# A change to a kernel

A Trainium2 kernel in Tile for eight cores. Each change is traced through the code before it is run; then its result is given, and at the end why.

## The inputs

From the reference program:

~~~python
kernel_name = 'mk_adj_preln_d2_adj_r2_cf1188'
~~~

The reference program's inputs, by name, type and shape, before any split over the cores:

~~~text
x: bfloat16 [2048, 512]
adj: bfloat16 [2048, 2048]
L1_gnn_W: bfloat16 [8, 512, 64]
L1_gnn_a1: bfloat16 [8, 64]
L1_gnn_a2: bfloat16 [8, 64]
L1_gnn_W1: bfloat16 [256, 512]
L1_gnn_b1: bfloat16 [256]
L1_gnn_W2: bfloat16 [128, 256]
L1_gnn_b2: bfloat16 [128]
L1_gnn_W3: bfloat16 [256, 128]
L1_gnn_b3: bfloat16 [256]
L1_gnn_W4: bfloat16 [512, 256]
L1_gnn_b4: bfloat16 [512]
~~~

## The kernel

This version passes the check below.

~~~python
import contextlib
from concourse.libnrt import PhysicalAddress, get_dma_mask_from_physical, logical_to_physical_core_id
from concourse import mybir
import concourse.bass as bass
BF = mybir.dt.bfloat16
F32 = mybir.dt.float32
ALU = mybir.AluOpType
AF = mybir.ActivationFunctionType
AX = mybir.AxisListType
GROUPS = [list(range(8))]
K1 = 8
K2 = 12
P1 = 7
BIG = 1e30
NWARM = 18
def input_shard_spec():
    return {}
def kernel(tc, ins, outs):
    nc = tc.nc
    V, A, P, T = nc.vector, nc.scalar, nc.gpsimd, nc.tensor
    x, adj = ins["x"], ins["adj"]
    out = outs[0]
    A.preload_act_table_set("natural_log_exp_and_others")
    def gather(dst, src, i):
        inc = cc.remote_dma_broadcast_einops(dst, src, remote_sem=cc.sems[i], repeat="R p f -> S p R f")
        cc.wait_inc(cc.sems[i], inc, acquire=[dst])
    with contextlib.ExitStack() as es:
        sb = es.enter_context(tc.sbuf_pool(name="sb", bufs=1))
        pt = es.enter_context(tc.psum_pool(name="pt", bufs=2))
        pm = es.enter_context(tc.psum_pool(name="pm", bufs=3))
        pa = es.enter_context(tc.psum_pool(name="pa", bufs=2))
        po = es.enter_context(tc.psum_pool(name="po", bufs=1))
        ident = sb.tile([128, 128], BF, name="ident")
        onesf = sb.tile([128, 128], BF, name="onesf")
        P.memset(onesf[:], 1.0)
        P.affine_select(ident[:], onesf[:], pattern=[[-1, 128]], compare_op=ALU.is_equal, fill=0.0,
                        base=0, channel_multiplier=1)
        stat = sb.tile([128, 8, 4], F32, name="stat")
        zf0 = sb.tile([128, 4096], BF, name="zf0")
        zf1 = sb.tile([128, 4096], BF, name="zf1")
        zf0c = [zf0[:, c * 2048:(c + 1) * 2048].rearrange("p (r f) -> p r f", r=8) for c in range(2)]
        dall = sb.tile([128, 8, 32], F32, name="dall")
        wst = [sb.tile([128, 8, 3, 2, 66], BF, name=f"wst{j}") for j in range(4)]
        cl = sb.tile([128, 8, 128], BF, name="cl")
        P.memset(cl[:], 0.0)
        P.memset(cl[32:33], 1.0)
        fin = [zf0[:].rearrange("p (r f) -> p r f", r=8), zf1[:].rearrange("p (r f) -> p r f", r=8)]
        cc = es.enter_context(tc.collective(replica_groups=GROUPS, sems=12,
                                            shared_outs=[stat[:], zf0[:], zf1[:], dall[:], cl[:], *(w[:] for w in wst)]))
        ET = mybir.EngineType
        es.enter_context(tc.manual_schedule(engines={ET.PE, ET.Activation, ET.DVE, ET.Pool}))
        zeros = sb.tile([128, 512], BF, name="zeros")
        V.memset(zeros[:], 0.0)
        epst = sb.tile([128, 1], F32, name="epst")
        V.memset(epst[:], 1e-5)
        rr = sb.tile([128, 8, 256], BF, name="rr")
        P.memset(rr[:], 0.0)
        P.tensor_scalar(rr[0:8], ident[0:8, 0:8].unsqueeze(2).to_broadcast([8, 8, 256]), -1.0, None, op0=ALU.mult)
        l0_cm = tc.sbuf_pool(name="l0", bufs=1)
        l0 = l0_cm.__enter__()
        row0 = nc.sync.partition_id() * 256
        arow = l0.tile([128, 2, 2048], BF, name="arow")
        acol = l0.tile([128, 16, 256], BF, name="acol")
        xo = sb.tile([128, 2, 512], BF, name="xo")
        xf = l0.tile([128, 16, 512], BF, name="xf")
        nc.sync.dma_start(out=xo[:], in_=x[bass.ds(row0, 256), :].rearrange("(t p) f -> p t f", p=128))
        for q in range(4):
            nc.sync.dma_start(out=arow[:, :, q * 512:(q + 1) * 512],
                              in_=adj[bass.ds(row0, 256), q * 512:(q + 1) * 512].rearrange("(t p) m -> p t m", p=128))
        for q in range(4):
            nc.sync.dma_start(out=acol[:, q * 4:(q + 1) * 4, :],
                              in_=adj[q * 512:(q + 1) * 512, bass.ds(row0, 256)].rearrange("(k p) n -> p k n", p=128))
        def load_x(lo, hi):
            nc.sync.dma_start(out=xf[:, lo:hi, :], in_=x[lo * 128:hi * 128, :].rearrange("(k p) f -> p k f", p=128))
        load_x(0, 4)
        load_x(4, 7)
        o1p = po.tile([128, 2, 256], F32, name="o1p", tag="o1p")
        def warm(n):
            for _ in range(n):
                T.matmul(o1p[:].rearrange("p a n -> p (a n)"), lhsT=zeros[:, 0:128], rhs=zeros[:], start=True, stop=False, skip_group_check=True)
        warm(8)
        st = sb.tile([128, 2, 6], F32, name="st")
        mv = sb.tile([128, 2, 2], F32, name="mv")
        for t in range(2):
            V.bn_stats(st[:, t, :], xo[:, t, :])
            V.bn_aggr(mv[:, t, :], st[:, t, :])
        vare = sb.tile([128, 2], F32, name="vare")
        nmean = sb.tile([128, 2], F32, name="nmean")
        V.tensor_scalar(vare[:], mv[:, :, 1], 1e-5, None, op0=ALU.add)
        sqv = sb.tile([128, 2], F32, name="sqv")
        V.tensor_scalar(nmean[:], mv[:, :, 0], -1.0, None, op0=ALU.mult)
        rsum = sb.tile([128, 2, 5], F32, name="rsum")
        V.memset(rsum[:, :, 4:5], 1.0)
        junk = l0.tile([128, 2, 512], BF, name="junk")
        at = sb.tile([128, 16, 256], BF, name="at")
        sp = l0.tile([128, 16, 256], BF, name="sp")
        rs = sb.tile([128, 2], F32, name="rs")
        tps = []
        degp = pm.tile([128, 2], F32, name="degp", tag="mm")
        T.matmul(degp[:], lhsT=zeros[:, 0:128], rhs=zeros[:, 0:2], start=True, stop=False, skip_group_check=True)
        def sum_cols(q):
            for k in range(q * 4, q * 4 + 4):
                for t in range(2):
                    T.matmul(degp[:, t:t + 1], lhsT=acol[:, k, t * 128:(t + 1) * 128], rhs=onesf[:, 0:1], start=False,
                             stop=k == 15, skip_group_check=True)
        def sum_rows(q):
            A.activation(junk[:, 0, :], arow[:, 0, q * 512:(q + 1) * 512], AF.Copy, scale=0.5, accum_out=rsum[:, 0, q:q + 1])
            V.tensor_scalar(junk[:, 1, :], arow[:, 1, q * 512:(q + 1) * 512], 0.5, 0.0, op0=ALU.mult, op1=ALU.add,
                            accum_out=rsum[:, 1, q:q + 1])
        def turn(q):
            tps.append(pt.tile([128, 4, 256], BF, name="tp", tag="tp"))
            for kk in range(4):
                for t in range(2):
                    k = q * 4 + kk
                    T.transpose(tps[q][:, kk, t * 128:(t + 1) * 128], arow[:, t, k * 128:(k + 1) * 128], ident[:])
        def keep(eng, q):
            (eng.copy if eng is A else eng.tensor_copy)(at[:, q * 4:(q + 1) * 4, :], tps[q][:])
        def add_s(q):
            V.tensor_tensor(sp[:, q * 4:(q + 1) * 4, :], at[:, q * 4:(q + 1) * 4, :], acol[:, q * 4:(q + 1) * 4, :], op=ALU.add)
        sum_rows(0)
        turn(0)
        keep(A, 0)
        sum_rows(1)
        turn(1)
        keep(V, 1)
        sum_rows(2)
        sum_rows(3)
        turn(2)
        sum_cols(0)
        sum_cols(1)
        turn(3)
        sum_cols(2)
        sum_cols(3)
        keep(A, 2)
        V.tensor_reduce(rs[:], rsum[:], axis=AX.X, op=ALU.add)
        A.activation(sqv[:], vare[:], AF.Ln)
        A.activation(sqv[:], sqv[:], AF.Exp, scale=0.5)
        keep(V, 3)
        add_s(0)
        warm(NWARM)
        deg = sb.tile([128, 2], F32, name="deg")
        qq_ = sb.tile([128, 2], F32, name="qq_")
        pay = sb.tile([128, 2, 2], F32, name="pay")
        dinv = sb.tile([128, 2], F32, name="dinv")
        dhal = sb.tile([128, 2], F32, name="dhal")
        V.scalar_tensor_tensor(deg[:], degp[:], 0.5, rs[:], op0=ALU.mult, op1=ALU.add)
        V.scalar_tensor_tensor(qq_[:], deg[:], 1e-30, vare[:], op0=ALU.max, op1=ALU.mult)
        add_s(1)
        A.activation(qq_[:], qq_[:], AF.Ln)
        A.activation(qq_[:], qq_[:], AF.Exp, scale=-0.5)
        V.scalar_tensor_tensor(pay[:, :, 0], deg[:], 0.0, qq_[:], op0=ALU.is_gt, op1=ALU.mult)
        V.tensor_mul(pay[:, :, 1], nmean[:], pay[:, :, 0])
        gather(stat[:], pay[:].rearrange("p t c -> p (t c)"), 0)
        for k in (7, 10, 13):
            V.tensor_copy(xf[:, k, 0:1], pay[:, 0, 0:1])
        add_s(2)
        load_x(7, 10)
        load_x(10, 13)
        load_x(13, 16)
        wsb = sb.tile([128, 4, 8, 64], BF, name="wsb")
        ab = sb.tile([128, 2, 512], BF, name="ab")
        w1 = sb.tile([128, 2, 512], BF, name="w1")
        w2 = sb.tile([128, 256], BF, name="w2")
        w3 = sb.tile([128, 2, 128], BF, name="w3")
        w4 = sb.tile([128, 4, 256], BF, name="w4")
        bb = sb.tile([128, 8], BF, name="bb")
        b4 = sb.tile([128, 512], BF, name="b4")
        for tl in (wsb[:, 0, 0, 0:1], wsb[:, 1, 0, 0:1], wsb[:, 2, 0, 0:1], wsb[:, 3, 0, 0:1], ab[:, 0, 0:1], ab[:, 1, 0:1],
                   w2[:, 0:1], w3[:, 0, 0:1]):
            P.tensor_copy(tl, pay[:, 0, 0:1])
        for kt in range(4):
            nc.sync.dma_start(out=wsb[:, kt], in_=ins["L1_gnn_W"][:, kt * 128:(kt + 1) * 128, :].rearrange("h p d -> p h d"))
        nc.sync.dma_start(out=ab[:, 0, :], in_=ins["L1_gnn_a1"][:, :].flatten().partition_broadcast(128))
        nc.sync.dma_start(out=ab[:, 1, :], in_=ins["L1_gnn_a2"][:, :].flatten().partition_broadcast(128))
        nc.sync.dma_start(out=w2[:], in_=ins["L1_gnn_W2"][:, :])
        nc.sync.dma_start(out=w3[:], in_=ins["L1_gnn_W3"][:, :].rearrange("(t p) f -> p t f", p=128))
        g = l0.tile([128, 16, 512], BF, name="g")
        for k in range(16):
            sc, bi = stat[:, k // 2, (k % 2) * 2:(k % 2) * 2 + 1], stat[:, k // 2, (k % 2) * 2 + 1:(k % 2) * 2 + 2]
            if k in (1, 3, 6, 8, 10, 12, 14):
                A.activation(g[:, k, :], xf[:, k, :], AF.Relu, bias=bi, scale=sc)
                continue
            eng = P if k == 15 else V
            eng.tensor_scalar(g[:, k, :], xf[:, k, :], sc, bi, op0=ALU.mult, op1=ALU.add)
            if k in (0, 2, 15):
                eng.tensor_scalar(g[:, k, :], g[:, k, :], 0.0, None, op0=ALU.max)
            elif k in (5, 9, 13):
                two = g[:, 4:6, :] if k == 5 else g[:, k - 2:k + 1:2, :]
                V.tensor_scalar(two, two, 0.0, None, op0=ALU.max)
            if k == 2:
                add_s(3)
        go = l0.tile([128, 2, 512], BF, name="go")
        V.tensor_mul(dinv[:], sqv[:], pay[:, :, 0])
        V.tensor_scalar(dhal[:], dinv[:], 0.5, None, op0=ALU.mult)
        for t in range(2):
            V.tensor_scalar(go[:, t, :], xo[:, t, :], pay[:, t, 0:1], pay[:, t, 1:2], op0=ALU.mult, op1=ALU.add)
            V.tensor_scalar(go[:, t, :], go[:, t, :], 0.0, dinv[:, t:t + 1], op0=ALU.max, op1=ALU.mult)
        wa = sb.tile([128, 4, 2, 8], BF, name="wa")
        wt = l0.tile([128, 4, 2, 8, 64], BF, name="wt")
        waf = sb.tile([128, 4, 2, 8], F32, name="waf")
        wrep = sb.tile([128, 4, 8, 128], BF, name="wrep")
        def make_wa(i, cs):
            for c in cs:
                (P if i else V).tensor_tensor(wt[:, c, i], wsb[:, c], ab[:, i, :].rearrange("p (h d) -> p h d", h=8), op=ALU.mult)
                V.tensor_reduce(waf[:, c, i, :], wt[:, c, i], axis=AX.X, op=ALU.add)
        zo = [l0.tile([128, 512], BF, name=f"zo{t}") for t in range(2)]
        zps = [pm.tile([128, 512], F32, name="zp", tag="mm") for t in range(2)]
        for t, k in [(t, k) for k in range(8) for t in range(2)] + [(t, k) for t in range(2) for k in range(8, 16)]:
            T.matmul(zps[t][:], lhsT=sp[:, k, t * 128:(t + 1) * 128], rhs=g[:, k, :], start=k == 0, stop=k == 15)
        for t in range(2):
            V.scalar_tensor_tensor(zo[t][:], zps[t][:], dhal[:, t:t + 1], go[:, t, :], op0=ALU.mult, op1=ALU.add)
            if t == 0:
                for c in range(2):
                    gather(zf0c[c], zo[0][:, c * 256:c * 256 + 256], 1 if c == 0 else 10)
            else:
                gather(fin[1], zo[1][:], 2)
                for tl in (w1[:, 0, 0:1], w4[:, 0, 0:1], bb[:, 0:1], bb[:, 2:3], bb[:, 3:4], b4[:, 0:1]):
                    P.tensor_copy(tl, zo[1][:, 0:1])
                nc.sync.dma_start(out=w1[:], in_=ins["L1_gnn_W1"][:, :].rearrange("(t p) f -> p t f", p=128))
                nc.sync.dma_start(out=b4[:], in_=ins["L1_gnn_b4"][:].partition_broadcast(128))
                nc.sync.dma_start(out=w4[:], in_=ins["L1_gnn_W4"][:, :].rearrange("(t p) f -> p t f", p=128))
                nc.sync.dma_start(out=bb[:, 0:2], in_=ins["L1_gnn_b1"][:].rearrange("(t p) -> p t", p=128))
                nc.sync.dma_start(out=bb[:, 2:3], in_=ins["L1_gnn_b2"][:].rearrange("(t p) -> p t", p=128))
                nc.sync.dma_start(out=bb[:, 3:5], in_=ins["L1_gnn_b3"][:].rearrange("(t p) -> p t", p=128))
            make_wa(0, (2 * t, 2 * t + 1))
        mask = sb.tile([128, 16, 256], BF, name="mask")
        mbias = sb.tile([128, 16 - K2, 256], BF, name="mbias")
        atg = at[:].rearrange("p (r t) n -> p t r n", t=2)
        V.tensor_copy(wa[:, :, 0], waf[:, :, 0])
        make_wa(1, range(4))
        P.tensor_copy(wrep[:], wa[:, :, 0, :].unsqueeze(3).to_broadcast([128, 4, 8, 128]))
        V.tensor_copy(wa[:, :, 1], waf[:, :, 1])
        P.tensor_scalar(mbias[:], atg[:, 1, K2 - 8:8], 0.0, -BIG, op0=ALU.is_le, op1=ALU.mult)
        P.tensor_scalar(mask[:].rearrange("p (t r) n -> p t r n", t=2), atg, 0.0, None, op0=ALU.is_gt)
        bf32 = sb.tile([128, 5], F32, name="bf32")
        w1t = sb.tile([128, 4, 256], BF, name="w1t")
        w2t = sb.tile([128, 2, 128], BF, name="w2t")
        w3t = sb.tile([128, 256], BF, name="w3t")
        w4t = sb.tile([128, 2, 512], BF, name="w4t")
        tp = pt.tile([128, 4, 128], BF, name="tp2", tag="tp")
        for c in range(2):
            T.transpose(tp[:, c, :], w2[:, c * 128:(c + 1) * 128], ident[:])
            T.transpose(tp[:, 2 + c, :], w3[:, c, :], ident[:])
        A.copy(w2t[:], tp[:, 0:2, :])
        A.copy(w3t[:], tp[:, 2:4, :].rearrange("p a b -> p (a b)"))
        st2 = sb.tile([128, 2, 6], F32, name="st2")
        mv2 = sb.tile([128, 2, 2], F32, name="mv2")
        rs2 = sb.tile([128, 2], F32, name="rs2")
        nb2 = sb.tile([128, 2], F32, name="nb2")
        h2 = sb.tile([128, 2, 512], BF, name="h2")
        h2t = sb.tile([128, 4, 256], BF, name="h2t")
        yps = [pm.tile([128, 512], F32, name="yp", tag="mm") for t in range(2)]
        for t in range(2):
            T.matmul(yps[t][:], lhsT=ident[:], rhs=xo[:, t, :], start=True, stop=False, skip_group_check=True)
        for c in range(2):
            for t in range(2):
                for r in range(8):
                    T.matmul(yps[t][:, c * 256:c * 256 + 256], lhsT=at[:, r * 2, t * 128:(t + 1) * 128], rhs=zf0c[c][:, r, :],
                             start=False, stop=False, skip_group_check=True)
        for t in range(2):
            for r in range(8):
                T.matmul(yps[t][:], lhsT=at[:, r * 2 + 1, t * 128:(t + 1) * 128], rhs=fin[1][:, r, :],
                         start=False, stop=r == 7, skip_group_check=True)
        l0_cm.__exit__(None, None, None)
        at_cm = tc.sbuf_pool(name="att", bufs=1)
        ap_ = at_cm.__enter__()
        wk_cm = tc.sbuf_pool(name="wk", bufs=2)
        wk = wk_cm.__enter__()
        dpt = pm.tile([128, 160], F32, name="dp", tag="mm")
        dp = dpt[:, 0:32].rearrange("p (t h) -> p t h", t=2)
        dtp = dpt[0:8, 32:160]
        rps, wps = {}, {}
        def make_d(t):
            for c in range(4):
                T.matmul(dp[:, t, :], lhsT=h2t[:, c, t * 128:(t + 1) * 128], rhs=wa[:, c].rearrange("p a h -> p (a h)"), start=c == 0, stop=c == 3)
        def make_r(j, ts=(0, 1)):
            if 0 in ts:
                rps[j] = pa.tile([128, 2, 256], F32, name="rp", tag="acc")
            n = slice(ts[0] * 128, ts[-1] * 128 + 128)
            for b in range(2):
                for c in range(4):
                    T.matmul(rps[j][:, b, n], lhsT=wrep[:, c, 2 * j + b, :], rhs=h2t[:, c, n], start=c == 0, stop=c == 3)
        def make_w(g, t):
            if t == 0:
                wps[g] = (pm if g else pt).tile([128, 2, 2, 2, 64], F32, name="wp", tag="mm" if g else "tp")
            for j in range(2):
                for c in range(4):
                    T.matmul(wps[g][:, j, t].rearrange("p a d -> p (a d)"), lhsT=h2t[:, c, t * 128:(t + 1) * 128],
                             rhs=wsb[:, c, g * 4 + j * 2:g * 4 + j * 2 + 2].rearrange("p h d -> p (h d)"), start=c == 0, stop=c == 3)
        def ln_stats(t):
            V.bn_stats(st2[:, t, :], yps[t][:])
            V.bn_aggr(mv2[:, t, :], st2[:, t, :])
            A.activation(rs2[:, t:t + 1], mv2[:, t, 1:2], AF.Ln, bias=epst[:, 0:1])
            A.activation(rs2[:, t:t + 1], rs2[:, t:t + 1], AF.Exp, scale=-0.5)
        def ln_rows(t):
            V.scalar_tensor_tensor(nb2[:, t:t + 1], mv2[:, t, 0:1], -1.0, rs2[:, t:t + 1], op0=ALU.mult, op1=ALU.mult)
            A.activation(h2[:, t, :], yps[t][:], AF.Relu, bias=nb2[:, t:t + 1], scale=rs2[:, t:t + 1])
        def ln_turn(t):
            hp = pt.tile([128, 4, 128], BF, name="tph", tag="tp")
            for c in range(4):
                T.transpose(hp[:, c, :], h2[:, t, c * 128:(c + 1) * 128], ident[:])
            V.tensor_copy(h2t[:, :, t * 128:(t + 1) * 128], hp[:])
        w1p = pa.tile([128, 4, 256], BF, name="w1p", tag="acc")
        w4p = pa.tile([128, 2, 512], BF, name="w4p", tag="acc")
        for c in range(4):
            for t in range(2):
                T.transpose(w1p[:, c, t * 128:(t + 1) * 128], w1[:, t, c * 128:(c + 1) * 128], ident[:])
        ln_stats(0)
        ln_rows(0)
        A.copy(w1t[:], w1p[:])
        V.bn_stats(st2[:, 1, :], yps[1][:])
        V.bn_aggr(mv2[:, 1, :], st2[:, 1, :])
        ln_turn(0)
        A.activation(rs2[:, 1:2], mv2[:, 1, 1:2], AF.Ln, bias=epst[:, 0:1])
        A.activation(rs2[:, 1:2], rs2[:, 1:2], AF.Exp, scale=-0.5)
        ln_rows(1)
        for c in range(2):
            for t in range(4):
                T.transpose(w4p[:, c, t * 128:(t + 1) * 128], w4[:, t, c * 128:(c + 1) * 128], ident[:])
        A.copy(w4t[:], w4p[:])
        make_d(0)
        make_w(0, 0)
        make_r(0, (0,))
        warm(4)
        ln_turn(1)
        make_d(1)
        for c in range(4):
            T.matmul(dtp, lhsT=wa[:, c, 1, :], rhs=h2t[:, c, 128:256], start=c == 0, stop=c == 3)
        clo = sb.tile([8, 128], BF, name="clo")
        dso = sb.tile([128, 2, 16], F32, name="dso")
        vo = sb.tile([128, 2, 8], F32, name="vo")
        co = sb.tile([128, 8], F32, name="co")
        rb = ap_.tile([128, 8, 256], BF, name="rb")
        c2 = ap_.tile([128, 16, 8, 2], BF, name="c2")
        negc = ap_.tile([128, 16, 8], F32, name="negc")
        who = ap_.tile([128, 4, 3, 2, 66], BF, name="who")
        def exp_r(j):
            A.activation(rb[:, 2 * j:2 * j + 2, :], rps[j][:], AF.Exp, scale=-0.8)
            V.tensor_copy(rr[32:33, 2 * j:2 * j + 2, :], rb[32:33, 2 * j:2 * j + 2, :])
        def send_w(j):
            vj = vo[:, :, j * 2:j * 2 + 2].unsqueeze(3)
            V.tensor_tensor(who[:, j, 0:2, :, 0:64], wps[j // 2][:, j % 2], vj.to_broadcast([128, 2, 2, 64]), op=ALU.mult)
            V.tensor_tensor(who[:, j, 2], who[:, j, 1], co[:, j * 2:j * 2 + 2].unsqueeze(2).to_broadcast([128, 2, 66]), op=ALU.mult)
            gather(wst[j][:].rearrange("p r t h d -> p r (t h d)"), who[:, j].rearrange("p t h d -> p (t h d)"), 4 + j)
        V.tensor_copy(dso[:], dp)
        gather(dall[:], dso[:].rearrange("p t h -> p (t h)"), 3)
        V.tensor_scalar(vo[:], dso[:, :, 8:16], 60.0, -60.0, op0=ALU.min, op1=ALU.max)
        A.activation(vo[:], vo[:], AF.Exp, scale=0.2)
        A.activation(clo[:], dtp, AF.Exp, scale=0.8)
        gather(cl[0:8], clo[:], 11)
        A.activation(co[:], dso[:, 1, 8:16], AF.Exp, scale=0.8)
        for j in range(4):
            V.tensor_copy(who[:, j, 0:2, :, 64:66], vo[:, :, j * 2:j * 2 + 2].unsqueeze(3).to_broadcast([128, 2, 2, 2]))
        make_r(0, (1,))
        make_w(0, 1)
        send_w(0)
        exp_r(0)
        for t in range(2):
            A.activation(c2[:, t * 8:t * 8 + 8], dall[:, :, t * 16 + 8:t * 16 + 16].unsqueeze(3).to_broadcast([128, 8, 8, 2]), AF.Exp, scale=0.8)
        V.tensor_scalar(negc[:], c2[:, :, :, 0], -1.0, None, op0=ALU.mult)
        make_r(1)
        make_w(1, 0)
        make_w(1, 1)
        for t in range(2):
            T.matmul(yps[t][:], lhsT=ident[:], rhs=b4[:], start=False, stop=True, skip_group_check=True)
        enct = ap_.tile([128, 4, 256], BF, name="enct")
        accs, ens = {}, {}
        def head(h):
            j, b = h // 2, h % 2
            four = "p k (n two) -> p k n two"
            xd = wk.tile([128, K1, 256], BF, name="xd")
            xa = wk.tile([128, K2 - K1, 256], BF, name="xa")
            qd = wk.tile([128, P1, 256], BF, name="qd", bufs=4)
            qp = wk.tile([128, K2 - P1, 256], BF, name="qp", bufs=4)
            qa = wk.tile([128, 16 - K2, 256], BF, name="qa", bufs=4)
            V.tensor_tensor(xd[:].rearrange(four, two=2),
                            rb[:, h, :].unsqueeze(1).to_broadcast([128, K1, 256]).rearrange(four, two=2),
                            c2[:, 0:K1, h, :].unsqueeze(2).to_broadcast([128, K1, 128, 2]), op=ALU.max)
            if h < 2:
                send_w(h + 1)
            V.tensor_tensor(qd[:], xd[:, 0:P1], mask[:, 0:P1], op=ALU.mult)
            for k in range(K1, K2):
                A.activation(xa[:, k - K1, :], rb[:, h, :], AF.Relu, bias=negc[:, k, h:h + 1])
            P.tensor_tensor(qp[:, 0:K1 - P1], xd[:, P1:K1], mask[:, P1:K1], op=ALU.mult)
            P.tensor_tensor(qp[:, K1 - P1:K2 - P1], xa[:], mask[:, K1:K2], op=ALU.mult)
            for k in range(K2, 16, 2):
                gp = pt.tile([128, 2, 256], F32, name="gp", tag="tp")
                T.matmul(gp[:].rearrange("p a n -> p (a n)"), lhsT=ident[:], rhs=mbias[:, k - K2:k - K2 + 2].rearrange("p a n -> p (a n)"),
                         start=True, stop=False, skip_group_check=True)
                for i in range(2):
                    T.matmul(gp[:, i, :], lhsT=cl[:, k + i - 8, :], rhs=rr[:, h, :], start=False, stop=True, skip_group_check=True)
                A.activation(qa[:, k - K2:k - K2 + 2, :], gp[:], AF.Relu)
            def mm():
                if b == 0:
                    accs[j] = pa.tile([128, 2, 2, 65], F32, name="acc", tag="acc")
                    T.matmul(accs[j][:].rearrange("p a t d -> p (a t d)"), lhsT=zeros[:, 0:128], rhs=zeros[:, 0:260], start=True, stop=False, skip_group_check=True)
                acc = accs[j]
                for t in range(2):
                    ns = slice(t * 128, (t + 1) * 128)
                    for k in range(K1, 16):
                        T.matmul(acc[:, b, t, :], lhsT=mask[:, k, ns], rhs=wst[j][:, k % 8, 2, b, 0:65],
                                 start=False, stop=False, skip_group_check=True)
                for k in [*range(P1), *range(K2, 16), *range(P1, K2)]:
                    q, i = (qd, k) if k < P1 else (qp, k - P1) if k < K2 else (qa, k - K2)
                    for t in range(2):
                        ns = slice(t * 128, (t + 1) * 128)
                        T.matmul(acc[:, b, t, :], lhsT=q[:, i, ns], rhs=wst[j][:, k % 8, k // 8, b, 0:65],
                                 start=False, stop=k == K2 - 1, skip_group_check=True)
            return mm
        zzs, ees, ens, tps = {}, {}, {}, {}
        def norm_a(j):
            acc = accs[j]
            rd = wk.tile([128, 2, 2], F32, name="rd")
            zz = zzs[j] = wk.tile([128, 2, 2, 64], F32, name="zz")
            ee = ees[j] = wk.tile([128, 2, 2, 64], F32, name="ee")
            V.reciprocal(rd[:], acc[:, :, :, 64])
            V.tensor_tensor(zz[:].rearrange("p t a d -> p a t d"), acc[:, :, :, 0:64], rd[:].unsqueeze(3).to_broadcast([128, 2, 2, 64]), op=ALU.mult)
            V.tensor_scalar(ee[:], zz[:], 0.0, None, op0=ALU.min)
        def norm_b(j):
            A.activation(ees[j][:], ees[j][:], AF.Exp)
        def norm_c(j):
            en = ens[j] = wk.tile([128, 2, 2, 64], BF, name="en")
            V.scalar_tensor_tensor(en[:], ees[j][:], -1.0, zzs[j][:], op0=ALU.add, op1=ALU.max)
        def norm_d(j):
            tp = tps[j] = pm.tile([128, 256], BF, name="tpe", tag="mm")
            for t in range(2):
                T.transpose(tp[:, t * 128:(t + 1) * 128], ens[j][:, t].rearrange("p a d -> p (a d)"), ident[:])
        def norm_e(j):
            A.copy(enct[:, j, :], tps[j][:])
        def norm_f(j):
            for o in range(2):
                T.matmul(o1p[:, o, :], lhsT=w1t[:, j, o * 128:(o + 1) * 128], rhs=enct[:, j, :], start=False, stop=j == 3, skip_group_check=True)
        mms = {}
        for h in range(8):
            if h >= 5 and h % 2:
                norm_b((h - 5) // 2)
            if h >= 6 and h % 2 == 0:
                norm_e((h - 6) // 2)
            mms[h] = head(h)
            if h == 0:
                exp_r(1)
                make_r(2)
                V.tensor_copy(bf32[:], bb[:, 0:5])
            elif h == 1:
                exp_r(2)
                make_r(3)
                send_w(3)
            elif h == 2:
                exp_r(3)
            if h >= 4 and h % 2 == 0:
                norm_a((h - 4) // 2)
            if h >= 2:
                mms[h - 2]()
            if h >= 5 and h % 2:
                norm_c((h - 5) // 2)
                norm_d((h - 5) // 2)
            if h >= 6 and h % 2 == 0:
                norm_f((h - 6) // 2)
        norm_e(1)
        mms[6]()
        norm_a(2)
        norm_b(2)
        norm_c(2)
        norm_f(1)
        norm_d(2)
        mms[7]()
        norm_e(2)
        norm_f(2)
        norm_a(3)
        norm_b(3)
        norm_c(3)
        norm_d(3)
        norm_e(3)
        norm_f(3)
        o1 = ap_.tile([128, 2, 256], BF, name="o1")
        o2 = ap_.tile([128, 256], BF, name="o2")
        o3 = ap_.tile([128, 2, 256], BF, name="o3")
        A.activation(o1[:, 0, :], o1p[:, 0, :], AF.Relu, bias=bf32[:, 0:1])
        V.tensor_scalar(o1[:, 1, :], o1p[:, 1, :], bf32[:, 1:2], 0.0, op0=ALU.add, op1=ALU.max)
        mp = pm.tile([128, 256], F32, name="mp", tag="mm")
        for c in range(2):
            T.matmul(mp[:], lhsT=w2t[:, c, :], rhs=o1[:, c, :], start=c == 0, stop=c == 1)
        A.activation(o2[:, 0:128], mp[:, 0:128], AF.Relu, bias=bf32[:, 2:3])
        V.tensor_scalar(o2[:, 128:256], mp[:, 128:256], bf32[:, 2:3], 0.0, op0=ALU.add, op1=ALU.max)
        for o in range(2):
            mp = pt.tile([128, 256], F32, name="mp", tag="tp")
            T.matmul(mp[:], lhsT=w3t[:, o * 128:(o + 1) * 128], rhs=o2[:], start=True, stop=True)
            if o == 0:
                A.activation(o3[:, o, :], mp[:], AF.Relu, bias=bf32[:, 3 + o:4 + o])
            else:
                V.tensor_scalar(o3[:, o, :], mp[:], bf32[:, 3 + o:4 + o], 0.0, op0=ALU.add, op1=ALU.max)
        for t in range(2):
            for c in range(2):
                T.matmul(yps[t][:], lhsT=o3[:, c, t * 128:(t + 1) * 128], rhs=w4t[:, c, :], start=False, stop=c == 1, skip_group_check=True)
        A.copy(fin[0][:, 0, :], yps[0][:])
        V.tensor_copy(fin[1][:, 0, :], yps[1][:])
        orow = out[:, :].rearrange("(r t p) f -> p r t f", p=128, t=2)
        for t in range(2):
            nc.sync.dma_start(out=orow[:, 0, t, :], in_=fin[t][:, 0, :])
        for arm in tc.SwitchCoreId([ET.Pool], n=128):
            node, here, rank = arm.node_id_4, int(arm) % 128, arm.logical % 8
            def physical(r):
                return logical_to_physical_core_id(arm.logical - rank + r, node, trn_type="TRN2")
            root = PhysicalAddress.from_phys(physical(0), node_id=node)
            for t in range(2):
                if rank:
                    cc.remote_dma(fin[t][:, rank, :], fin[t][:, 0, :], remote_sem=cc.sems[8 + t], pid=root.pnc, routing_id=root.rid,
                                  dma_engine_mask=get_dma_mask_from_physical(here, physical(0)))
                else:
                    inc = sum(get_dma_mask_from_physical(physical(r), here).bit_count() for r in range(1, 8))
                    cc.wait_inc(cc.sems[8 + t], inc, acquire=[fin[t][:, 1:8, :]])
        for t in range(2):
            nc.sync.dma_start(out=orow[:, 1:8, t, :], in_=fin[t][:, 1:8, :])
        wk_cm.__exit__(None, None, None)
        at_cm.__exit__(None, None, None)
~~~

## The check

Each version is built for the chip and then run in the instruction-level simulator with its race detector on. The run must end, and the outputs must be finite and agree with the reference within bounds. A version can fail by a data race, a semaphore race, a deadlock, NaN or inf, wrong values, a read of memory that it has not written, or a refusal by the build. The simulator fills memory that was never written with NaN and refuses most reads of bytes that still belong to an earlier tile. Tile gives a tile its slot at its first write; tiles of one tag take their slots in the order in which the code first writes them, while other ready work may be reordered; a deadlock over slots is found when the kernel is built.

## Change 1, to the kernel above

~~~diff
--- before.py
+++ after.py
@@ -12,6 +12,7 @@
 K2 = 12
 P1 = 7
 BIG = 1e30
+LIMIT = 60.0
 NWARM = 18
 def input_shard_spec():
     return {}
@@ -408,6 +409,79 @@
                                  start=False, stop=k == K2 - 1, skip_group_check=True)
             return mm
         zzs, ees, ens, tps = {}, {}, {}, {}
+        far = sb.tile([128, 4], F32, name="far")
+        bad = sb.tile([128, 1], BF, name="bad")
+        flag = sb.tile([1, 1], mybir.dt.int32, name="flag")
+        def check_range():
+            V.tensor_reduce(far[:, 0:1], dall[:].rearrange("p r c -> p (r c)"), axis=AX.X, op=ALU.max, apply_absolute_value=True)
+        def check_rows():
+            V.tensor_reduce(far[:, 1:2], accs[0][:, 0, :, 64], axis=AX.X, op=ALU.min)
+            V.tensor_scalar(far[:, 2:3], far[:, 1:2], 0.0, None, op0=ALU.is_le)
+            V.scalar_tensor_tensor(bad[:], far[:, 0:1], LIMIT, far[:, 2:3], op0=ALU.is_gt, op1=ALU.add)
+        def sum_bad():
+            fp = pm.tile([1, 1], F32, name="fp", tag="mm")
+            T.matmul(fp[:], lhsT=onesf[:, 0:1], rhs=bad[:], start=True, stop=True)
+            V.tensor_copy(flag[:], fp[:])
+        def slow_attention():
+            with tc.sbuf_pool(name="sl", bufs=1) as sl:
+                identf = sl.tile([128, 128], F32, name="identf")
+                onesl = sl.tile([128, 128], F32, name="onesl")
+                diag = sl.tile([128, 4, 128], F32, name="diag")
+                ar = sl.tile([128, 2048], BF, name="ar")
+                yes = sl.tile([128, 2048], F32, name="yes")
+                no = sl.tile([128, 2048], F32, name="no")
+                e = sl.tile([128, 2048], F32, name="e")
+                pr = sl.tile([128, 2048], BF, name="pr")
+                prt = sl.tile([128, 4, 128], BF, name="prt")
+                iv = sl.tile([128, 8, 2, 8], F32, name="iv")
+                top = sl.tile([128, 4], F32, name="top")
+                zs = sl.tile([128, 64], F32, name="zs")
+                es_ = sl.tile([128, 64], F32, name="es_")
+                ens_ = sl.tile([128, 2, 64], BF, name="ens_")
+                V.tensor_copy(identf[:], ident[:])
+                V.memset(onesl[:], 1.0)
+                dv = dall[:].rearrange("p r (t c) -> p r t c", t=2)[:, :, :, 8:16]
+                V.tensor_scalar(iv[:], dv, 60.0, -60.0, op0=ALU.min, op1=ALU.max)
+                A.activation(iv[:], iv[:], AF.Exp, scale=-0.2)
+                for t in range(2):
+                    nc.sync.dma_start(out=ar[:], in_=adj[bass.ds(row0 + t * 128, 128), :])
+                    V.tensor_scalar(yes[:], ar[:], 0.0, None, op0=ALU.is_gt)
+                    V.tensor_scalar(no[:], yes[:], 1.0, 9e15, op0=ALU.subtract, op1=ALU.mult)
+                    for h in range(8):
+                        j, b = h // 2, h % 2
+                        for q in range(4):
+                            ep = pt.tile([128, 512], F32, name="ep", tag="tp")
+                            for kk in range(4):
+                                k = q * 4 + kk
+                                V.tensor_scalar(diag[:, kk], identf[:], dv[:, k // 2, k % 2, h:h + 1], None, op0=ALU.mult)
+                                T.matmul(ep[:, kk * 128:kk * 128 + 128], lhsT=onesl[:], rhs=diag[:, kk], start=True, stop=True)
+                            V.tensor_scalar(e[:, q * 512:q * 512 + 512], ep[:], dso[:, t, h:h + 1], None, op0=ALU.add)
+                        V.scalar_tensor_tensor(e[:], e[:], 0.2, e[:], op0=ALU.mult, op1=ALU.max)
+                        V.tensor_tensor(e[:], e[:], yes[:], op=ALU.mult)
+                        V.tensor_tensor(e[:], e[:], no[:], op=ALU.add)
+                        V.tensor_reduce(top[:, 0:1], e[:], axis=AX.X, op=ALU.max)
+                        V.tensor_scalar(e[:], e[:], top[:, 0:1], None, op0=ALU.subtract)
+                        A.activation(pr[:], e[:], AF.Exp, accum_out=top[:, 1:2])
+                        zp = pa.tile([128, 64], F32, name="zps", tag="acc")
+                        for q in range(4):
+                            pp = pt.tile([128, 4, 128], BF, name="pp", tag="tp")
+                            for kk in range(4):
+                                k = q * 4 + kk
+                                T.transpose(pp[:, kk], pr[:, k * 128:k * 128 + 128], ident[:])
+                                V.tensor_scalar(prt[:, kk], pp[:, kk], iv[:, k // 2, k % 2, h:h + 1], None, op0=ALU.mult)
+                                T.matmul(zp[:], lhsT=prt[:, kk], rhs=wst[j][:, k // 2, k % 2, b, 0:64], start=k == 0, stop=k == 15)
+                        V.reciprocal(top[:, 2:3], top[:, 1:2])
+                        V.tensor_scalar(zs[:], zp[:], top[:, 2:3], None, op0=ALU.mult)
+                        V.tensor_scalar(es_[:], zs[:], 0.0, None, op0=ALU.min)
+                        A.activation(es_[:], es_[:], AF.Exp)
+                        V.scalar_tensor_tensor(ens_[:, b], es_[:], -1.0, zs[:], op0=ALU.add, op1=ALU.max)
+                        if b:
+                            pe_ = pm.tile([128, 128], BF, name="pe_", tag="mm")
+                            T.transpose(pe_[:], ens_[:].rearrange("p a d -> p (a d)"), ident[:])
+                            A.copy(enct[:, j, t * 128:t * 128 + 128], pe_[:])
+                for o in range(2):
+                    for j in range(4):
+                        T.matmul(o1p[:, o, :], lhsT=w1t[:, j, o * 128:(o + 1) * 128], rhs=enct[:, j, :], start=j == 0, stop=j == 3, skip_group_check=True)
         def norm_a(j):
             acc = accs[j]
             rd = wk.tile([128, 2, 2], F32, name="rd")
@@ -447,6 +521,12 @@
                 send_w(3)
             elif h == 2:
                 exp_r(3)
+                check_range()
+            elif h == 5:
+                check_rows()
+                sum_bad()
+            elif h == 7:
+                unsafe = nc.values_load(flag[:], engines=[ET.PE, ET.Activation, ET.DVE, ET.SP], min_val=0, max_val=256)
             if h >= 4 and h % 2 == 0:
                 norm_a((h - 4) // 2)
             if h >= 2:
@@ -472,6 +552,9 @@
         norm_d(3)
         norm_e(3)
         norm_f(3)
+        wk_cm.__exit__(None, None, None)
+        with tc.If(unsafe > 0):
+            slow_attention()
         o1 = ap_.tile([128, 2, 256], BF, name="o1")
         o2 = ap_.tile([128, 256], BF, name="o2")
         o3 = ap_.tile([128, 2, 256], BF, name="o3")
@@ -511,5 +594,4 @@
                     cc.wait_inc(cc.sems[8 + t], inc, acquire=[fin[t][:, 1:8, :]])
         for t in range(2):
             nc.sync.dma_start(out=orow[:, 1:8, t, :], in_=fin[t][:, 1:8, :])
-        wk_cm.__exit__(None, None, None)
         at_cm.__exit__(None, None, None)
~~~

### Trace

1. Hunks in diff order.
 - `LIMIT = 60.0`: a Python constant.
 - Three `sb` tiles: `far` [128,4] F32, `bad` [128,1] BF, `flag` [1,1] int32.
 - Four helpers: `check_range` (reads `dall`), `check_rows` (reads `accs[0]`), `sum_bad` (a `pm` tile on tag "mm", writes `flag`), `slow_attention` (pool `sl`, tags "tp", "acc", "mm", rewrites `enct` and `o1p`).
 - Calls at h==2 and h==5, and `values_load` at h==7 for PE, Activation, DVE and SP.
 - `wk_cm.__exit__` moves from the end to just before `with tc.If(unsafe > 0)`.

2. `check_range` at h==2. Is `dall` filled under that name? `gather(dall[:], ..., 3)` ends in `cc.wait_inc(..., acquire=[dst])`, and the kernel's own `c2` activation already reads it before head 0. Its [128,256] view reduces to [128,1] F32, so no narrow accumulation arises. `far[:, 0:1]` is written before h==5. This closes.

3. `check_rows` at h==5. Is `accs[0]` complete and still in its slot? `mms[0]()` is written at h=2 and `mms[1]()` at h=3. `accs[1]` is first written at h=4 by `mms[2]()`, `accs[2]` at h=6 by `mms[4]()`. Tag "acc" has two slots, so `accs[2]` takes the slot of `accs[0]`, and the new read at h=5 is traced before that write. `accs[0][:, 0, :, 64]` is [128,2], head 0, the same column that `norm_a(0)` read at h=4. Column 64 is written, since every product writes 0:65. The read closes.

4. Values there. `is_le` gives 0 or 1 in `far[:, 2:3]`; `bad` is (far0 > 60) + that, so 0, 1 or 2, exact in bf16. The four `far` columns in use are 0, 1 and 2, each written by V before V reads it; the waits between those V instructions come from Tile's tracking.

5. `sum_bad`. Does `fp` find a slot on "mm"? The tag has three slots; `yps[0]` and `yps[1]` hold two until the end. The third goes `dpt`, then `wps[1]`, then now `fp`, then `tpe` of `norm_d(0)`. `wps[1]` is last read by `send_w(3)` at h==1 (`send_w(2)` comes inside head(1)). So it is free by h==5. `fp` is read only by `V.tensor_copy(flag[:], fp[:])`, traced before `norm_c(0)` and `norm_d(0)` in the same iteration, so `tpe` gets the slot afterwards.

6. Do PE and DVE wait on each other there? PE order at h=5: gp matmuls of head 5, fp matmul, `mms[3]`, the transpose. DVE order: xd, qd of head 5, three check instructions, the flag copy, `norm_c(0)`. The checks need `mms[0]` and `mms[1]`, earlier on PE. The fp matmul needs `bad`; the copy needs fp. The gp matmuls need ACT's relus of head 4 to free "tp", and ACT has `norm_b(0)`, whose `ees[0]` DVE wrote at h=4, only after them. No edge runs backwards.

7. Operand rules. The fp matmul contracts 128 partitions, lhsT [128,1], rhs [128,1], both bf16, F32 output [1,1] in a bank of its own with start and stop. So `first_mm` clears bits only there; the open group in `o1p` lies in the `po` bank. VectorE reads that F32 value and writes int32 to SBUF: one PSUM input, SBUF output.

8. `values_load` at h==7. `flag` is at most 2·128 = 256, matching `max_val=256`. Every listed engine waits for the copy of h==5, which precedes it on DVE. Which engines run `slow_attention`? Its instructions are on V, A, T and `nc.sync`; no P. That is exactly the list. How the builder treats Pool at the `If` is not printed; nothing inside needs Pool, and the register is not used on it.

9. Moving the `wk` exit. Is any `wk` tile used after it? `rd`, `zz`, `ee`, `en` end in `norm_d(3)`; `qd`, `qp`, `qa` in `mms[7]()`. After the `If` come `o1`, `o2`, `o3` from `ap_`. No later use. `at_cm` still exits last, so nesting holds. `wk` held about 50 KiB (xd and xa 12288 bytes, q tiles 32768, the rest about 5 KiB); `sl` holds 512+512+2048+4096+3·8192+4096+1024+512 plus under 1 KiB, about 38 KiB. The peak does not grow; `sb` grows by a few padded lines.

10. `slow_attention`, first trip: t=0, h=0, q=0. `ep` [128,512] F32 is one bank; four matmuls of 128 columns each with start and stop. Each clears the bank's bits, but none accumulates, and the data of the earlier columns stays. `diag` scales the identity by `dv`, and ones times diag gives d of column n on each row. `dso[:, t, h:h+1]` is the own-row half, 0:8; `dv` takes 8:16. These match `make_d`.

11. Does the block order agree? `ar` has natural columns, k = 2r+t. `dv[:, k // 2, k % 2]`, `iv` and `wst[j][:, k // 2, k % 2, b]` all use r = k//2, t = k%2. The fast path's `k % 8, k // 8` belongs to its `t r` mask order. Both are consistent. `iv` undoes the exp(0.2 d) in `who`, with the same clip.

12. Middle and last trips. `zps` accumulates k=0..15 in its bank, `pp` transposes write another bank. At h=1, 3, 5, 7 `pe_` takes the third "mm" slot; `ens_[:, 0]` was written at the even head before. The last trip, t=1, h=7, fills `enct[:, 3, 128:256]`, so all of `enct` is rewritten. Then `o1p`: o=0 runs start at j=0 to stop at j=3, then o=1 starts. That start clears the bits for o=0, already complete; its data stays. Dropping the earlier fast result is the purpose.

13. Is the block taken? |d| above 60 or a head-0 row sum of zero would set it. A zero sum would give `V.reciprocal` an infinite value in the passing code, so sums are positive; the size of d is not printed, but either way steps 10 to 12 give the right `enct`. When skipped, `o1p` keeps the fast value.

14. Ordering across the `If`. `ar` loads reuse `wk` bytes and wait for the releases; `o1p` is read after the block by ACT and V. These dependences go through Tile's tracked accesses, and the `If` is scheduled as one unit. The fp32 matmul of `onesl` and `diag` has both operands F32, legal for TensorE. Transposes write bf16 into `pp` and `pe_`, the input dtype, as the Trainium skill's PSUM page requires.

15. Weighing. No certain fault was found. The riskiest new access is the `check_rows` read of `accs[0]`, closed by `accs[2]` first being written in `mms[4]()` at h=6, and `fp` on "mm", closed by `V.tensor_copy(flag[:], fp[:])` before `norm_d(0)`. What remains is unseen builder behaviour around the conditional, a small chance of refusal or hang. The forecast is a pass.

Verdict before the run: it passes the check (chance of passing: 77 in 100).

### Result

The version deadlocked.

~~~text
concourse.bass_interp.DeadlockException: Deadlock detected!
Tile pe__1607 (needed by I-1374, BassTileConditionalBlock from kernel.py::556) is waiting for a slot of tag 'mm' of pool 'pm' (bufs=3); only 2 of that tag's slots are held (by yp_464, yp_465), but this control-flow block can't start until as many are free as its body uses.
If the tiles on a line above must be live at the same time, raise bufs= for their tag or give some of them another tag.
Core 0, ins I-3102, InstActivation from kernel.py::561 deadlocked waiting for instruction I-3093, InstMatmult from kernel.py::484 to complete in instruction I-3102
Core 0, ins I-3102, InstActivation from kernel.py::561 deadlocked waiting for instruction I-3097, InstMatmult from kernel.py::484 to complete in instruction I-3102
Core 0, ins I-3102, InstActivation from kernel.py::561 deadlocked waiting for instruction I-1374, BassTileConditionalBlock from kernel.py::556 to start in instruction I-3102
Core 0, ins I-3103, InstTensorScalarPtr from kernel.py::562 deadlocked waiting for instruction I-3102, InstActivation from kernel.py::561 to complete in instruction I-3103
Core 0, ins I-3103, InstTensorScalarPtr from kernel.py::562 deadlocked waiting for instruction I-3097, InstMatmult from kernel.py::484 to complete in instruction I-3103
Core 0, ins I-3103, InstTensorScalarPtr from kernel.py::562 deadlocked waiting for instruction I-1374, BassTileConditionalBlock from kernel.py::556 to start in instruction I-3103
Core 0, ins I-3105, InstMatmult from kernel.py::565 deadlocked waiting for instruction I-3102, InstActivation from kernel.py::561 to complete in instruction I-3105
Core 0, ins I-3105, InstMatmult from kernel.py::565 deadlocked waiting for instruction I-3088, InstMatmult from kernel.py::480 to start in instruction I-3105
Core 0, ins I-3105, InstMatmult from kernel.py::565 deadlocked waiting for instruction I-1374, BassTileConditionalBlock from kernel.py::556 to start in instruction I-3105
[cut]
~~~

## Trying a fix

The message says that I-1374, the conditional block of `tc.If(unsafe > 0)`, cannot start: `pe_` is waiting on tag 'mm' of `pm` (bufs=3), where `yp_464` and `yp_465` hold two slots. Those are `yps[0]` and `yps[1]`, read by `A.copy(fin[0][:, 0, :], yps[0][:])` and its partner only after the block, so one slot is free. The body writes eight separate `pe_` tiles, one for each odd head in both trips over `t`; its demand is therefore likely more than one slot, reserved before entry, although step 12 counted one at a time. I-3102 waits behind the block. The rest of the message is cut. The line at fault allocates `pe_` from `pm`. A repair can use a tag with no holder across the block: `tp` of `pt` qualifies, and its two slots are already rotated by `ep` and `pp`.

~~~diff
--- before.py
+++ after.py
@@ -477,5 +477,5 @@
                         V.scalar_tensor_tensor(ens_[:, b], es_[:], -1.0, zs[:], op0=ALU.add, op1=ALU.max)
                         if b:
-                            pe_ = pm.tile([128, 128], BF, name="pe_", tag="mm")
+                            pe_ = pt.tile([128, 128], BF, name="pe_", tag="tp")
                             T.transpose(pe_[:], ens_[:].rearrange("p a d -> p (a d)"), ident[:])
                             A.copy(enct[:, j, t * 128:t * 128 + 128], pe_[:])
~~~

The body then asks nothing of 'mm'. Both `tp` slots are free once head 7's last `gp` is read by its relu, and both `acc` slots once `norm_a(3)` has read `accs[3]`. Inside, `pe_` follows the last `pp` and is freed by `A.copy` before later `ep` tiles need its slot. PSUM stays at eight banks. Remaining risk lies in the block's registers, the reused `wk` space and faults the deadlock hid; a pass is more likely than not. Chance of passing: 80 in 100.

The patched version passed the check.

The run confirms that moving `pe_` off "mm" lets the block start; the patched version was not run on a chip. The patch cures the fault and gives up no part of the change, but `pe_` now shares two `tp` slots with `ep` and `pp`. The result does not show whether the block was taken, so the values of `slow_attention` are not proven. `check_rows` still covers head 0 alone.

## Why change 1 failed

The deciding rule is in the message: as it puts it for tag 'mm', this control-flow block can't start until as many of that tag's slots are free as its body uses. Before the change no control-flow block wrote tiles of this tag, and the arms of `tc.SwitchCoreId` allocate none: the `tpe` tiles took the third "mm" slot one after another, each freed by `norm_e`. The two held slots cannot come free first, because the reads of `yps` need `o3`, and through `o1` they need `o1p`, which the block rewrites.

On a chip. The build stops while the instructions are being ordered, so no program exists and nothing reaches a chip.

The trace in hindsight. Step 12 went wrong: "`pe_` takes the third "mm" slot". It assumed that one free slot serves the tiles in turn, as it would in straight-line code. Step 14 stated that "the `If` is scheduled as one unit", yet never asked what slots the unit needs before it starts.

Step 5 already held the other half: `yps[0]` and `yps[1]` "hold two until the end". In the printed lines that end lies behind the block.

Step 15 named the `fp` tile on "mm" as a risk and closed it rightly, but it passed over `pe_` on the same tag. The patched version moves that tile alone and passes, which bears this out.

Step 13 argued positive sums from the passing code's `V.reciprocal`; that is an inference from an earlier result, not a line that bounds them, and the deadlock did not depend on it. Step 4 miscounted: `far` has four columns, but only the three that it lists are in use; this did not matter either.

To carry over. When a conditional block is added whose body allocates tiles from an existing pool, count for each tag the slots held by tiles that are still to be read after the block, and check that the rest cover what the body uses before it may start, not just one tile at a time.
